# A change to a kernel

A Trainium2 kernel in raw Bass. Each change is traced through the code before it is run; then its result is given, and at the end why.

## The inputs

From the reference program:

~~~python
kernel_name = 'mk_xattn_ffn_d1_seqx_r4_0f6130'
~~~

The reference program's inputs, by name, type and shape:

~~~text
x: float32 [64, 128, 256]
ctx_768: float32 [64, 128, 192]
mask_BxS2_bk0: bool [64, 128]
L0_xattn_ln_x_g: float32 [192]
L0_xattn_ln_x_b: float32 [192]
L0_xattn_ln_l_g: float32 [256]
L0_xattn_ln_l_b: float32 [256]
L0_xattn_qn_g: float32 [64]
L0_xattn_kn_g: float32 [64]
L0_xattn_Wq: float32 [256, 256]
L0_xattn_Wkv: float32 [512, 192]
L0_xattn_Wlkv: float32 [512, 256]
L0_xattn_Wo: float32 [256, 256]
L0_xattn_bo: float32 [256]
L0_ffn_router_weight: float32 [32, 256]
L0_ffn_router_bias: float32 [32]
L0_ffn_gate_w: float32 [32, 128, 256]
L0_ffn_up_w: float32 [32, 128, 256]
L0_ffn_down_w: float32 [32, 256, 128]
L0_ffn_shared_gate_w: float32 [256, 256]
L0_ffn_shared_up_w: float32 [256, 256]
L0_ffn_shared_down_w: float32 [256, 256]
~~~

## The kernel

This version passes the check below. Parts that the changes do not touch are left out, as marked.

~~~python
import concourse.bass as bass
from concourse import mybir
from contextlib import ExitStack
P = 128
NB, D, DC = 64, 256, 192
H, DH = 4, 64
E, I, TOPK, NG = 32, 128, 4, 4
UNITS = NB // 2
T = NB * P
ROW = D + 2
TILES = (T * TOPK + E * (P - 1)) // P
SLOTS = 8
# ... lines 13 to 16 left out
LN_EPS, RMS_EPS = 1e-5, 1e-8
SCALE, ROUTE_SCALE = DH ** -0.5, 2.5
NEG = 1e30
BIG = 3e38
NOWHERE = T * TOPK + 7
class Unit:
    def __init__(self, i, par):
        self.i, self.par = i, par
        self.n = 2 * i + par
    def __add__(self, d):
        q, r = divmod(self.par + d, 2)
        return Unit(self.i + q, r)
    def exists(self):
        return not isinstance(self.n, int) or 0 <= self.n < UNITS
def ge(eng, sem, value):
    if isinstance(value, int) and value <= 0:
        return
    eng.wait_ge(sem, value)
def upto(value, cap):
    return min(value, cap) if isinstance(value, int) else value
def at(start, n):
    return slice(start, start + n) if isinstance(start, int) else bass.ds(start, n)
def steps_of_phase_a(eng, step, peeled=4):
    for s in range(4):
        step(Unit(s // 2, s % 2))
    with eng.Fori(2, (UNITS + 2 - peeled) // 2) as i:
        step(Unit(i, 0))
        step(Unit(i, 1))
    for s in range(UNITS + 2 - peeled, UNITS + 2):
        step(Unit(s // 2, s % 2))
def steps_of_phase_c(eng, step):
    for s in range(2):
        step(Unit(0, s))
    with eng.Fori(1, UNITS // 2 - 1) as i:
        step(Unit(i, 0))
# ... lines 52 to 65 stand in the diff
    ALU, ACT, AX = mybir.AluOpType, mybir.ActivationFunctionType, mybir.AxisListType.X
    lists = nc.dram_tensor("lists", [TILES * P, ROW], fp32).ap()
    expert_out = nc.dram_tensor("expert_out", [T * TOPK, D], fp32).ap()
    tile_table = nc.dram_tensor("tile_table", [NPT * P], i32).ap()
    with ExitStack() as c:
        def sb(name, shape, dt=fp32):
            return c.enter_context(nc.sbuf_tensor(name, shape, dt))
        def pb(name, shape):
            return c.enter_context(nc.psum_tensor(name, shape, fp32))
        def sem(name):
            return c.enter_context(nc.semaphore(name))
        x1 = sb("x1", [P, NB, D])
        mr = sb("mr", [P, NB, 2])
# ... lines 79 to 104 left out
        sq = part(2, 3 * D)
# ... lines 106 to 114 left out
        vv = part(4 * 2, H, DH + 1)
        wj = part(2, TOPK, E)
        assert used[0] <= E * 3 * D
        w_gu = arena[:, 0:E * 2 * D].rearrange("p (e k n) -> p e k n", e=E, k=2)
        w_dn = arena[:, E * 2 * D:E * 3 * D].rearrange("p (e n) -> p e n", e=E)
        pay = sb("pay", [P, 4, TOPK, ROW])
        mask_u8 = sb("mask_u8", [1, 2, 2, P], u8)
        mask_row = sb("mask_row", [1, 2, 2, 2, 2 * P], bf16)
        ones_row = sb("ones_row", [1, P], bf16)
        ones_sq = sb("ones_sq", [P, P], bf16)
        tri = sb("tri", [P, P], bf16)
        gl, bl = sb("gl", [P, 2]), sb("bl", [P, 2])
        gx, bx = sb("gx", [P, 2]), sb("bx", [P, 2])
        gqk = sb("gqk", [P, 3])
# ... lines 129 to 139 stand in the diff
        sc = sb("sc", [P, 2, E])
        sfc = sb("sfc", [P, 2, E])
        g8 = sb("g8", [P, 2, NG, 8])
        gs = sb("gs", [P, 2, 10])
        gr = sb("gr", [P, 2, 10])
        m8 = sb("m8", [P, 2, 8])
        gm = sb("gm", [P, 2, NG])
        t36 = sb("t36", [P, 2, 36])
# ... lines 148 to 150 left out
        wts = sb("wts", [P, 2, E])
        wsum = sb("wsum", [P, 2])
        before = sb("before", [P, 2, E], bf16)
# ... lines 154 to 157 left out
        new = sb("new", [P, 1, E])
# ... lines 159 to 163 left out
        history = sb("history", [P, UNITS, E])
        code = sb("code", [P, 2, E])
        code2 = sb("code2", [P, 2, E])
        c8 = sb("c8", [P, 2, 8])
        w4 = sb("w4", [P, 2, TOPK])
        slot = sb("slot", [P, 2, 2, TOPK], i32)
        place = sb("place", [P, 2, TOPK], i32)
# ... lines 171 to 175 left out
        hist_j = sb("hist_j", [P, UNITS * E], bf16)
# ... lines 177 to 183 left out
        made = sem("made")
# ... lines 185 to 187 left out
        hats, xhat = sem("hats"), sem("xhat")
# ... lines 189 to 192 left out
        sq_full, ss_done, scaled = sem("sq_full"), sem("ss_done"), [sem("scaled0"), sem("scaled1")]
        s_full, m_done, exp_done = sem("s_full"), sem("m_done"), sem("exp_done")
        pt_full, pt_ev = sem("pt_full"), sem("pt_ev")
        pv_full, on_done, ot_full, ot_ev = sem("pv_full"), sem("on_done"), sem("ot_full"), sem("ot_ev")
        y_full, y_done = sem("y_full"), sem("y_done")
        pay_x, lg_full, lg_exp = sem("pay_x"), sem("lg_full"), sem("lg_exp")
        ch_done, pos_full = sem("ch_done"), sem("pos_full")
        before_done = sem("before_done")
# ... lines 201 to 207 stand in the diff
        table_made = sem("table_made")
        table_out, table_in = sem("table_out"), sem("table_in")
        dB = sem("dB")
        blank = [sem("blank0"), sem("blank1")]
        blank_start = sem("blank_start")
        weights_e = sem("weights_e")
        rows = pay.rearrange("p a k n -> p (a k) n")
        xs = [rows[:, n, :] for n in range(SLOTS)]
# ... lines 216 to 232 left out
        sd_full, dC, dD, res_done = sem("sd_full"), sem("dC"), sem("dD"), sem("res_done")
        stored = [sem("stored0"), sem("stored1")]
        block = c.enter_context(nc.Block())
        def apart(eng, sem, value):
            if isinstance(value, int):
                return ge(eng, sem, value)
            value = eng.to_reg(value)
            eng.wait_ge(made, MADE)
# ... lines 241 to 247 stand in the diff
            return 16 * (t // SLOTS) if isinstance(t, int) else 16 // SLOTS * (t - n)
        def rsqrt(link, y, v, g, t):
            link(nc.vector.tensor_scalar(g.bitcast(i32), v.bitcast(i32), -0.5, float(0x5f3759df), ALU.mult, ALU.add))
            link(nc.vector.tensor_tensor(t, g, g, ALU.mult))
            link(nc.vector.tensor_tensor(t, t, v, ALU.mult))
            link(nc.vector.scalar_tensor_tensor(t, t, -10.0 / 3.0, t, ALU.add, ALU.mult))
            link(nc.vector.scalar_tensor_tensor(g, t, 5.0, g, ALU.add, ALU.mult))
            link(nc.vector.scalar_tensor_tensor(t, g, -27.0 / 1024.0, g, ALU.mult, ALU.mult))
            link(nc.vector.tensor_tensor(t, t, v, ALU.mult))
            link(nc.vector.scalar_tensor_tensor(y, t, 9.0 / 16.0, g, ALU.add, ALU.mult))
        def col(v, a, b):
            return v[a:b].rearrange("(p o) -> p o", o=1)
        def wide(v):
            return v.rearrange("(a n) -> a n", a=1).to_broadcast([P, v.shape[0]])
        er = arena[:, 0:2 * 2 * TOPK * D].rearrange("p (a j k n) -> p a j k n", a=2, j=2, k=TOPK)
        used[0] = 2 * 2 * TOPK * D
# ... lines 264 to 269 left out
        def _(sp):
            for dst, src in (
# ... lines 272 to 280 left out
                (gqk[0:DH, 1:2], col(qn_g, 0, DH)), (gqk[DH:P, 1:2], col(qn_g, 0, DH)),
                (gqk[0:DH, 2:3], col(kn_g, 0, DH)), (gqk[DH:P, 2:3], col(kn_g, 0, DH)),
# ... lines 283 to 286 left out
            ):
                sp.dma_start(dst, src).then_inc(consts, 16)
            def load(u):
                apart(sp, hats, u.n - 1)
                apart(sp, mask_ready, u.n - 1)
                sp.dma_start(x1[:, at(2 * u.n, 2), :],
                             x[at(2 * u.n, 2)].rearrange("j p n -> p j n")).then_inc(loaded[u.par], 16)
                sp.dma_start(c_in[:, u.par], ctx[at(2 * u.n, 2)].rearrange("j p n -> p j n"))\
                  .then_inc(loaded[u.par], 16)
                sp.dma_start(mask_u8[0:1, u.par], mask[0:1, at(2 * u.n, 2), :])\
                  .then_inc(loaded[u.par], 16)
            def blank_pages(at_page, n, signal):
                for m in range(0, n, FILL):
                    sp.dma_start(lists[at((at_page + m) * P, FILL * P), :].rearrange("(k p) n -> p k n", p=P),
                                 pad[:, :, :]).then_inc(signal, 16)
            def blank_unit(u):
                apart(sp, blank[u.par], BLANK_UNIT * u.i)
                blank_pages(2 * TOPK * u.n + E, 2 * TOPK, blank[u.par])
            def step(s):
                if (s + 3).exists():
                    load(s + 3)
                if s.exists():
                    blank_unit(s)
            load(Unit(0, 0))
            load(Unit(0, 1))
            sp.wait_ge(made, MADE)
            blank_pages(0, E, blank_start)
            load(Unit(1, 0))
# ... lines 315 to 320 stand in the diff
            sp.dma_start(w_dn, down).then_inc(weights_e, 16)
            sp.wait_ge(table_made, 1)
            sp.dma_start(tile_table.rearrange("(c p) -> p c", p=P), tab_pc[:, :]).then_inc(table_out, 16)
            sp.wait_ge(table_out, 16)
            sp.dma_start(tab[0:1, :], tile_table.rearrange("(a n) -> a n", a=1)).then_inc(table_in, 16)
            sp.wait_ge(table_in, 16)
            sp.wait_ge(scat[0], 16 * 8 * UNITS // 2)
            sp.wait_ge(scat[1], 16 * 8 * UNITS // 2)
            for par in range(2):
                sp.wait_ge(blank[par], BLANK_UNIT * UNITS // 2)
            def load_tile(t, n):
                if not (isinstance(t, int) and t < SLOTS):
                    apart(sp, xst_full, t - SLOTS + 1)
                    apart(sp, dest_kept, t - SLOTS + 1)
                sp.dma_start(xs[n], lists[at(t * P, P), :]).then_inc(xs_in[n], 16)
            for n in range(SLOTS):
                load_tile(n, n)
            with sp.Fori(SLOTS, TILES - SLOTS + 1, SLOTS) as t:
                for n in range(SLOTS):
                    load_tile(t + n, n)
            for n in range(SLOTS):
                sp.wait_ge(y_out[n], 16 * (TILES // SLOTS))
            sp.wait_ge(dn_full, TILES)
            er_d = expert_out.rearrange("(b p k) n -> p b k n", p=P, k=TOPK)
            out_d = out.rearrange("b p n -> p b n")
            def load_er(u):
                apart(sp, dC, u.n - 1)
                sp.dma_start(er[:, u.par], er_d[:, at(2 * u.n, 2)]).then_inc(er_in[u.par], 16)
# ... lines 349 to 352 left out
            with sp.Fori(2, UNITS // 2) as i:
# ... lines 354 to 356 left out
        def _(pool):
            pool.memset(ident[:, :], 0.0).then_inc(q3, 1)
            pool.memset(tri[:, :], 0.0).then_inc(q3, 1)
            pool.memset(ones_sq[:, :], 1.0).then_inc(made, 1)
            pool.memset(ones_row[:, :], 1.0).then_inc(made, 1)
            pool.memset(ones_e[:, :], 1.0).then_inc(made, 1)
            pool.memset(mask_row[:, :, :, :, :], 0.0).then_inc(q3, 1)
            pool.memset(vv[:, :, :, :], 1.0).then_inc(made, 1)
            pool.memset(before[:, :, :], 0.0).then_inc(made, 1)
            pool.memset(gs[:, :, :], BIG).then_inc(made, 1)
            pool.memset(t36[:, :, :], BIG).then_inc(made, 1)
# ... lines 368 to 373 stand in the diff
                      allow_small_or_imprecise_dtypes=True).then_inc(made, 1)
            pool.iota(place[:, :, :], pattern=[[P * TOPK, 2], [1, TOPK]], base=0,
                      channel_multiplier=TOPK).then_inc(made, 1)
            pool.wait_ge(q3, 3)
            pool.affine_select(out=ident[:, :], in_=ident[:, :], compare_op=ALU.not_equal, fill=1.0,
                               base=0, pattern=[[-1, P]], channel_multiplier=1).then_inc(made, 1)
            pool.affine_select(out=tri[:, :], in_=tri[:, :], compare_op=ALU.is_ge, fill=1.0,
                               base=0, pattern=[[-1, P]], channel_multiplier=1).then_inc(made, 1)
            pool.wait_ge(made, MADE)
            def mask_bias(u):
                apart(pool, loaded[u.par], 48 * (u.i + 1))
                apart(pool, s_full, 2 * (u.n - 1))
                pool.tensor_scalar(mask_row[0:1, u.par, :, 0, 0:P], mask_u8[0:1, u.par], NEG, -NEG,
# ... lines 387 to 401 stand in the diff
                link(pool.tensor_scalar(t, h, -10.0 / 3.0, None, ALU.add))
                link(pool.tensor_tensor(t, t, h, ALU.mult))
                link(pool.tensor_scalar(t, t, 5.0, None, ALU.add))
                link(pool.tensor_tensor(g, t, g, ALU.mult))
# ... lines 406 to 415 stand in the diff
            def add_bias(u):
                apart(pool, hats, u.n + 1)
                xu = x1[:, at(2 * u.n, 2), :]
                pool.tensor_tensor(xu, xu, bo_b[:, :].rearrange("p (o n) -> p o n", o=1).to_broadcast([P, 2, D]),
                                   ALU.add).then_inc(biased, 1)
            def places(u):
                apart(pool, pay_x, 2 * u.n + 2)
                apart(pool, placed, 2 * u.n)
                pool.tensor_copy(pay[:, 2 * u.par:2 * u.par + 2, :, D + 1:ROW].bitcast(i32),
                                 place[:, :, :].rearrange("p j (k o) -> p j k o", o=1)).then_inc(placed, 1)
# ... lines 426 to 432 stand in the diff
                apart(pool, blank[u.par], BLANK_UNIT * (u.i + 1))
                for j in range(2):
                    for k in range(TOPK):
                        pool.indirect_dma_start(
# ... lines 437 to 442 stand in the diff
                    add_bias(s + 2)
                if (s + -2).exists():
                    places(s + -2)
# ... lines 446 to 454 stand in the diff
            steps_of_phase_a(pool, step)
            def keep_dest(t, n):
                apart(pool, xs_in[n], arrived(t, n))
                apart(pool, y_out[n], left(t, n))
                pool.tensor_copy(dest[:, n, :], xs[n][:, D:ROW].bitcast(i32)).then_inc(dest_kept, 1)
            def scatter_tile(t, n):
                apart(pool, dest_kept, t + 1)
                apart(pool, yy_done, t + 1)
                pool.indirect_dma_start(
                    expert_out, bass.IndirectOffsetOnAxis(ap=dest[:, n, 1:2], axis=0),
                    yy[n], None, bounds_check=T * TOPK - 1, oob_is_err=False).then_inc(y_out[n], 16)
# ... lines 466 to 476 left out
        def _(pe):
            pe.wait_ge(consts, 16 * CONSTS)
            pe.wait_ge(made, MADE)
            def turn_inputs(u):
# ... lines 481 to 487 left out
                pe.wait_ge(hats, u.n + 1)
# ... lines 489 to 493 left out
            def turn_n1(u):
                pe.wait_ge(pay_x, 2 * u.n + 2)
                pe.wait_ge(e_x, upto(u.n + 3, UNITS))
                pe.wait_ge(e_k, upto(2 * u.n + 4, NB))
                ge(pe, e_n, u.n)
                for j in range(2):
                    for k in range(2):
                        m = pe.transpose(ps[0][:, k * D + j * P:k * D + (j + 1) * P],
                                         pay[:, 2 * u.par + j, 0, k * P:(k + 1) * P], ident[:, :])
# ... lines 503 to 528 left out
            def turn_k(u, j):
                bank = ps[1 - j]
                pe.wait_ge(scaled[j], u.n + 1)
# ... lines 532 to 547 left out
            def scores(u, j):
# ... lines 549 to 555 left out
                for ch in range(2):
                    for r in range(2):
                        rows = slice(r * DH, (r + 1) * DH)
# ... lines 559 to 569 left out
            def mix_values(u, j):
# ... lines 571 to 574 left out
                for g in range(H):
                    h = 2 * (g % 2) + g // 2
                    for key in range(2):
                        m = pe.matmul(psO[:, g * (DH + 1):(g + 1) * (DH + 1)],
# ... lines 579 to 587 left out
            def out_proj(u, j):
                b = 2 * u.n + j
                pe.wait_ge(ot_ev, b + 1)
                pe.wait_ge(pb_free, upto(2 * u.n + 4, NB))
# ... lines 592 to 594 left out
            def logits(u):
                pe.wait_ge(e_n, u.n + 1)
                ge(pe, ranks_read, u.n)
                pe.wait_ge(pc_free, upto(2 * u.n + 6, NB))
# ... lines 599 to 603 left out
            def positions(u):
                pe.wait_ge(ch_done, u.n + 1)
                pe.wait_ge(lg_exp, upto(u.n + 1, UNITS))
                pe.wait_ge(pc_free, upto(2 * u.n + 8, NB))
# ... lines 608 to 665 left out
            pe.wait_ge(rows_ready, UNITS)
# ... lines 667 to 684 left out
            def down_proj(t, n, e):
                pe.wait_ge(hh_done, t + 1)
                ge(pe, yy_done, t - 1)
                pe.matmul(dbank[n % 2][:, 0:D], hh[:, n % 4, :],
                          w_dn[:, at(e, 1), :].rearrange("p a n -> p (a n)"), start=True, stop=True)\
                  .then_inc(dn_full, 1)
            def expert(t):
                return pe.value_load(tab[0:1, at(t, 1)], min_val=0, max_val=E - 1)
# ... lines 693 to 700 left out
            with pe.Fori(SLOTS, TILES - 2 * SLOTS + 1, SLOTS) as t:
                pe.load(now_regs, tab[0:1, at(t - 1, SLOTS)])
# ... lines 703 to 743 left out
                if (s + 1).exists():
                    shared_turn(s + 1)
                if s.exists():
                    shared_up(s, 1)
            shared_turn(Unit(0, 0))
            steps_of_phase_c(pe, step)
        @block.scalar
        def _(act):
# ... lines 752 to 758 stand in the diff
                                       ACT.Identity, bias=nb[:, j:j + 1], scale=ra[:, j:j + 1])
                a.then_inc(xhat, 1)
                ge(act, t_c, u.n)
                for j in range(2):
                    a = act.activation(c_hat[:, j, :], c_in[:, u.par, j, :],
                                       ACT.Identity, bias=nb[:, 2 + j:3 + j], scale=ra[:, 2 + j:3 + j])
# ... lines 765 to 771 stand in the diff
            def inputs(u):
                act.wait_ge(t_x, u.n + 1)
                ge(act, pc_full, 2 * u.n)
                for k in range(2):
                    a = act.activation(lnT[:, k, :], ps[0][:, k * D:(k + 1) * D], ACT.Identity,
                                       bias=bl[:, k:k + 1], scale=gl[:, k:k + 1])
                a.then_inc(e_x, 1)
                act.wait_ge(t_c, u.n + 1)
# ... lines 780 to 782 left out
            def projected_q(u, j):
                b = 2 * u.n + j
                act.wait_ge(pa_full, b + 1)
                ge(act, ss_done, b - 1)
                act.activation(sq[:, j, 0:2 * D], ps[2][:, :], ACT.Square)
                ge(act, scaled[j], u.n)
                act.activation(raw[:, j, 0:2 * D], ps[2][:, :], ACT.Copy).then_inc(pa_free, 1)
            def projected_kv(u, j):
                b = 2 * u.n + j
                act.wait_ge(pb_full, b + 1)
                act.activation(sq[:, j, 2 * D:3 * D], ps[3][:, 0:D], ACT.Square).then_inc(sq_full, 1)
                act.activation(raw[:, j, 2 * D:3 * D], ps[3][:, 0:D], ACT.Copy)
                ge(act, pv_full, 2 * u.n - 3 + j)
                act.activation(vv[:, 4 * u.par + 2 * j, :, 0:DH],
                               ps[3][:, D:2 * D].rearrange("p (h d) -> p h d", d=DH), ACT.Copy).then_inc(pb_free, 1)
                act.wait_ge(pc_full, b + 1)
                act.activation(vv[:, 4 * u.par + 2 * j + 1, :, 0:DH],
                               ps[4][:, 0:D].rearrange("p (h d) -> p h d", d=DH), ACT.Copy).then_inc(pc_free, 1)
# ... lines 801 to 838 left out
            def step(s):
# ... lines 840 to 842 left out
                if a.exists():
                    projected_q(a, 0)
                    projected_kv(a, 0)
# ... lines 846 to 849 left out
                if a.exists():
                    projected_q(a, 1)
# ... lines 852 to 855 left out
                if a.exists():
                    projected_kv(a, 1)
# ... lines 858 to 868 left out
                if a.exists():
                    k_copy(a, 1)
                if cc.exists():
                    logit_exp(cc)
                if a.exists():
                    q_copy(a)
                if (s + 2).exists():
                    inputs(s + 2)
            act.wait_ge(gains, 2)
            normalise(Unit(0, 0))
            inputs(Unit(0, 0))
            normalise(Unit(0, 1))
            for j in range(2):
                projected_q(Unit(0, 0), j)
                projected_kv(Unit(0, 0), j)
            k_copy(Unit(0, 0), 0)
            k_copy(Unit(0, 0), 1)
            q_copy(Unit(0, 0))
            inputs(Unit(0, 1))
            steps_of_phase_a(act, step)
            act.wait_ge(table_in, 16)
            act.wait_ge(weights_e, 16 * 5)
            def rows_copy(t, n, e):
                act.wait_ge(xst_full, t + 1)
                ge(act, gu_full, t - 1)
                act.activation(xsT[:, n % 2, :], ps[n % 2][:, 0:D], ACT.Copy).then_inc(xst_ev, 1)
                act.activation(w_now[n % 2], w_gu[:, at(e, 1)].rearrange("p a k n -> p (a k) n"), ACT.Copy)\
# ... lines 896 to 900 left out
            def expert(t):
                return act.value_load(tab[0:1, at(t, 1)], min_val=0, max_val=E - 1)
# ... lines 903 to 908 left out
            with act.Fori(SLOTS, TILES - 2 * SLOTS + 1, SLOTS) as t:
                act.load(next_regs, tab[0:1, at(t + 2, SLOTS)])
# ... lines 911 to 928 left out
            def store(u):
                act.wait_ge(res_done, 2 * u.n + 2)
                act.dma_start(out_d[:, at(2 * u.n, 2), :], res[:, u.par]).then_inc(stored[u.par], 16)
# ... lines 932 to 942 left out
            for s in stored:
                act.wait_ge(s, 16 * UNITS // 2)
        @block.vector
        def _(dve):
            dve.wait_ge(consts, 16 * CONSTS)
            dve.wait_ge(made, MADE)
            def chain(order, per_unit, u):
                n = [0]
                def link(ins, before_plain=False):
                    n[0] += 1
                    ins.then_inc(order, 1)
                    (apart if before_plain else ge)(dve, order, per_unit * u.n + n[0])
                return link, n
            dve.tensor_tensor(gqk[:, 0:1], gqk[:, 1:2], gqk[:, 2:3], ALU.mult).then_inc(gains, 1)
            dve.wait_ge(gains, 1)
            dve.tensor_scalar(gqk[:, 0:1], gqk[:, 0:1], SCALE, None, ALU.mult).then_inc(gains, 1)
            dve.wait_ge(gains, 2)
            def parts_of(run):
                return run.exists(), (run + -3).exists()
            def input_statistics(run):
                apart(dve, loaded[run.par], 48 * (run.i + 1))
                for j in range(2):
                    dve.bn_stats(stats[:, j, :], x1[:, at(2 * run.n + j, 1), :].rearrange("p a n -> p (a n)"))
                    m = dve.bn_stats(stats[:, 2 + j, :], c_in[:, run.par, j, :])
                m.then_inc(dI, 1)
            def x1_statistics(run):
                link, n = chain(dN, N_LINKS, run)
                new, old = parts_of(run)
                if old:
                    u = run + -3
                    apart(dve, y_done, 2 * u.n + 2)
                    for j in range(2):
                        m = dve.bn_stats(stats[:, 4 + j, :], x1[:, at(2 * u.n + j, 1), :].rearrange("p a n -> p (a n)"))
                    link(m, True)
                else:
                    link(dve.bn_stats(stats[:, 4, :], c_in[:, run.par, 0, :]), True)
                if new:
                    apart(dve, dI, run.n + 1)
# ... lines 981 to 1010 stand in the diff
                ge(dve, exp_done, b - 1)
                dve.tensor_reduce(nmax[:, j, :], psS[:, :, :, :].rearrange("p r k n -> p (r k) n"), AX, ALU.max,
                                  negate=True).then_inc(m_done, 1)
            def normalise_o(u, j):
                b = 2 * u.n + j
                dve.wait_ge(pv_full, b + 1)
                ge(dve, ot_full, b)
                o = psO[:, 0:H * (DH + 1)].rearrange("p (g d) -> p g d", d=DH + 1)
                dve.reciprocal(rden[:, :], o[:, :, DH]).then_inc(dS, 1)
                dve.wait_ge(dS, b + 1)
                dve.tensor_tensor(o_n.rearrange("p (k r d) -> p r k d", k=2, r=2),
                                  o[:, :, 0:DH].rearrange("p (r k) d -> p r k d", k=2),
                                  rden[:, :].rearrange("p (r k o) -> p r k o", k=2, o=1).to_broadcast([P, 2, 2, DH]),
                                  ALU.mult).then_inc(on_done, 1)
            def residual(u, j):
                b = 2 * u.n + j
                dve.wait_ge(y_full, b + 1)
                dve.wait_ge(biased, u.n + 1)
                xb = x1[:, at(b, 1), :].rearrange("p a n -> p (a n)")
# ... lines 1030 to 1039 stand in the diff
                dve.tensor_tensor(*scaling(1), ALU.mult).then_inc(scaled[1], 1)
            def choose_groups(u):
                link, n = chain(dR, R_LINKS, u)
                dve.wait_ge(lg_exp, u.n + 1)
                link(dve.tensor_scalar(esc[:, :, :], esc[:, :, :], 1.0, None, ALU.add))
                link(dve.reciprocal(sc[:, :, :], esc[:, :, :]))
                link(dve.tensor_tensor(sfc[:, :, :], sc[:, :, :], rb_b[:, :, :].to_broadcast([P, 2, E]), ALU.add), True)
                for j in range(2):
                    for g in range(NG):
                        m = dve.max(g8[:, j, g, :], sfc[:, j, 8 * g:8 * g + 8])
                link(m)
                link(dve.tensor_tensor(gs[:, :, 0:NG], g8[:, :, :, 0], g8[:, :, :, 1], ALU.add), True)
# ... lines 1052 to 1058 left out
            def choose_experts(u):
                link, n = chain(dR, R_LINKS, u)
                n[0] = G_LINKS
                for j in range(2):
                    m = dve.tensor_tensor(t36[:, j, 0:E].rearrange("p (g e) -> p g e", g=NG),
                                          sfc[:, j, :].rearrange("p (g e) -> p g e", g=NG),
                                          gm[:, j, :].rearrange("p (g o) -> p g o", o=1).to_broadcast([P, NG, E // NG]),
                                          ALU.mult)
# ... lines 1067 to 1069 left out
                link(m, True)
                for j in range(2):
                    m = dve.match_replace(r36[:, j, :], n8[:, j, :], t36[:, j, :], -BIG)
                link(m)
                ge(dve, pos_full, u.n)
                link(dve.tensor_tensor(chosen[:, u.par], r36[:, :, 0:E], t36[:, :, 0:E], ALU.not_equal))
                dve.tensor_tensor(before[:, 1 - u.par, :], before[:, u.par, :], chosen[:, u.par, 0, :], ALU.add)\
                   .then_inc(ch_done, 1)
# ... lines 1078 to 1086 stand in the diff
                rank = ps[4][:, D + 2 * E:D + 4 * E].rearrange("p (j e) -> p j e", j=2)
                both = [P, 2, E]
                dve.tensor_tensor(later[:, :, :], rank, kept[:, :, :].to_broadcast(both), ALU.is_ge)
                dve.scalar_tensor_tensor(code[:, :, :], rank, 1.0, off[:, :, :].to_broadcast(both), ALU.add, ALU.add)
                dve.tensor_scalar(need_i[:, :], ps[4][:, D + 4 * E:D + 5 * E], float(P - 1), None, ALU.add)\
                   .then_inc(ranks_read, 1)
            def assign(u):
                link, n = chain(dR, R_LINKS, u)
# ... lines 1095 to 1102 stand in the diff
                link(dve.tensor_tensor(delta[:, :, :], off_n[:, :, :], off[:, :, :], ALU.subtract))
                dve.tensor_tensor(later[:, :, :], later[:, :, :], delta[:, :, :].to_broadcast(both), ALU.mult)
                link(dve.scalar_tensor_tensor(moved[:, :, :], new[:, :, :], 0.0, delta[:, :, :], ALU.is_gt, ALU.mult))
                dve.tensor_tensor(code[:, :, :], code[:, :, :], later[:, :, :], ALU.add)
                dve.tensor_tensor(off[:, :, :], off[:, :, :], moved[:, :, :], ALU.add)
                dve.tensor_copy(kept[:, :, :], need[:, :, :])
                link(dve.tensor_copy(history[:, at(u.n, 1), :], given[:, u.par:u.par + 1, :]))
                link(dve.tensor_tensor(code2[:, :, :], code[:, :, :], chosen[:, u.par], ALU.mult), True)
                for j in range(2):
                    m = dve.max(c8[:, j, :], code2[:, j, :])
                link(m)
                for j in range(2):
                    for k in range(TOPK):
# ... lines 1116 to 1127 stand in the diff
                run = s + 2
                if s.exists():
# ... lines 1130 to 1136 stand in the diff
                    choose_groups(r)
                if s.exists():
                    maxima(s, 1)
                if r.exists():
                    choose_experts(r)
                if a.exists():
                    square_sums(a, 1)
                if s.exists():
                    normalise_o(s, 0)
# ... lines 1146 to 1150 left out
                    residual(s, 0)
                    normalise_o(s, 1)
                if (s + 3).exists():
                    input_statistics(s + 3)
                if r.exists():
                    assign(r)
                if s.exists():
                    residual(s, 1)
# ... lines 1159 to 1165 stand in the diff
            scale_second(Unit(0, 0))
            steps_of_phase_a(dve, step, peeled=6)
            for q in range(NPT):
                m = dve.tensor_scalar(hist_j[:, :], history[:, :, :].rearrange("p u e -> p (u e)"), first[:, q:q + 1],
                                      0.0, ALU.is_le, ALU.add, accum_out=page_e[:, q:q + 1])
                m.then_inc(dB, 1)
                dve.wait_ge(dB, q + 1)
            dve.tensor_copy(page_i[:, :], page_e[:, :]).then_inc(dB, 1)
            dve.wait_ge(dB, NPT + 1)
            dve.tensor_scalar(tab_pc[:, :], page_i[:, :], E - 1, None, ALU.bitwise_and).then_inc(table_made, 1)
            def hidden(t, n):
                dve.wait_ge(sg_done, t + 1)
                ge(dve, dn_full, t - 3)
                dve.tensor_tensor(hh[:, n % 4, :], sg[:, n % 4, :], ps[2 + n % 2][:, P:2 * P], ALU.mult)\
                   .then_inc(hh_done, 1)
            dbank = [psS[:, 0].rearrange("p a n -> p (a n)"), psS[:, 1].rearrange("p a n -> p (a n)")]
            def weigh_result(t, n):
# ... lines 1183 to 1185 left out
                dve.tensor_scalar(yy[n], dbank[n % 2][:, 0:D], dest[:, n, 0:1].bitcast(fp32), None, ALU.mult)\
# ... lines 1187 to 1198 left out
            def norm_again(u):
                ge(dve, nt_full, u.n - 1)
                for j in range(2):
                    b = at(2 * u.n + j, 1)
                    m = dve.tensor_scalar(n1h[:, u.par, j, :], x1[:, b, :].rearrange("p a n -> p (a n)"),
                                          mr[:, b, 0:1].rearrange("p a n -> p (a n)"),
                                          mr[:, b, 1:2].rearrange("p a n -> p (a n)"), ALU.subtract, ALU.mult)
                m.then_inc(nh, 1)
            def shared_hidden(u, mm):
                dve.wait_ge(ssg_done, 2 * u.n + mm + 1)
                ge(dve, sd_full, 2 * (u.n - 1))
                dve.tensor_tensor(shh[:, u.par, mm, :], shs[:, u.par, mm, :], ps[2 + 2 * mm][:, 0:D], ALU.mult)\
                   .then_inc(sh_done, 1)
            def sum_rows(u):
                dve.wait_ge(er_in[u.par], 16 * (u.i + 1))
                dve.tensor_tensor(e2, er[:, u.par, :, 0:2, :], er[:, u.par, :, 2:4, :], ALU.add).then_inc(dC, 1)
                dve.wait_ge(dC, u.n + 1)
                dve.tensor_tensor(esum, e2[:, :, 0, :], e2[:, :, 1, :], ALU.add).then_inc(dD, 1)
                dve.wait_ge(dD, 2 * u.n + 1)
                ge(dve, stored[u.par], 16 * u.i)
                dve.tensor_tensor(res[:, u.par], esum, x1[:, at(2 * u.n, 2), :], ALU.add).then_inc(dD, 1)
                dve.wait_ge(dD, 2 * u.n + 2)
            def add_shared(u):
                for j in range(2):
                    dve.wait_ge(sd_full, 2 * u.n + j + 1)
                    dve.tensor_tensor(res[:, u.par, j, :], res[:, u.par, j, :], dbank[j][:, 0:D], ALU.add)\
# ... lines 1225 to 1269 left out
~~~

## The check

Each version is built for the chip and then run in the instruction-level simulator with its race detector on. The run must end, and the outputs must be finite and agree with the reference within bounds. A version can fail by a data race, a semaphore race, a deadlock, NaN or inf, wrong values, a read of memory that it has not written, or a refusal by the build. The simulator fills memory that was never written with NaN and refuses most reads of bytes that still belong to an earlier tile.

## Change 1, to the kernel above

~~~diff
--- before.py
+++ after.py
@@ -52,14 +52,13 @@
         step(Unit(i, 1))
     for s in range(UNITS - 2, UNITS + 1):
         step(Unit(s // 2, s % 2))
-RSQRT_STEPS = 8
-N_LINKS = 4 + RSQRT_STEPS
-G_LINKS, C_LINKS, R_LINKS = 8, 16, 26
-H_LINKS = 12
-K_LINKS = 1 + RSQRT_STEPS
+N_LINKS = 2
+G_LINKS, C_LINKS, R_LINKS = 8, 13, 23
+K_LINKS = 9
+V_LINKS = 13
 BLANK_UNIT = 16 * 2 * TOPK // FILL
 CONSTS = 23
-MADE = 16
+MADE = 17
 def build(nc, x, ctx, mask, ln_x_g, ln_x_b, ln_l_g, ln_l_b, qn_g, kn_g, wq, wkv, wlkv, wo, bo,
           rw, rb, gate, up, down, sgate, sup, sdown, out):
     fp32, bf16, i32, u8 = mybir.dt.float32, mybir.dt.bfloat16, mybir.dt.int32, mybir.dt.uint8
@@ -129,11 +128,11 @@
         bo_b = sb("bo_b", [P, D])
         rb_b = sb("rb_b", [P, 1, E])
         stats = sb("stats", [P, 6, 6])
-        mv = sb("mv", [P, 6, 2])
-        va, ra, nb = sb("va", [P, 6]), sb("ra", [P, 6]), sb("nb", [P, 6])
-        ss, rq = sb("ss", [P, 24]), sb("rq", [P, 24])
-        ry, rt = sb("ry", [P, 6]), sb("rt", [P, 6])
-        hy, ky = sb("hy", [P, 3, 12]), sb("ky", [P, 2, 12])
+        mv, nm = sb("mv", [P, 6, 2]), sb("nm", [P, 6])
+        var0, dev0 = sb("var0", [P, 18]), sb("dev0", [P, 18])
+        ra, nb = dev0[:, 0:6], sb("nb", [P, 6])
+        var1, dev1 = sb("var1", [P, 12]), sb("dev1", [P, 12])
+        hy, ky = sb("hy", [P, 3, 18]), sb("ky", [P, 2, 12])
         nmax = sb("nmax", [P, 2, H])
         rden = sb("rden", [P, H])
         esc = sb("esc", [P, 2, E])
@@ -201,7 +200,8 @@
         rows_ready = sem("rows_ready")
         scat = [sem("scat0"), sem("scat1")]
         dI, dK, dN, dR, dS = sem("dI"), sem("dK"), sem("dN"), sem("dR"), sem("dS")
-        q3, qH = sem("q3"), sem("qH")
+        q3, qV, weighed = sem("q3"), sem("qV"), sem("weighed")
+        var_ready = sem("var_ready")
         placed = sem("placed")
         biased = sem("biased")
         ranks_read = sem("ranks_read")
@@ -241,7 +241,7 @@
             eng.wait_ge(sem, value)
         def scaling(j):
             return (nqk[:, j, :].rearrange("p (g d) -> p g d", d=DH), raw[:, j, :].rearrange("p (g d) -> p g d", d=DH),
-                    rq[:, 12 * j:12 * j + 12].rearrange("p (g o) -> p g o", o=1).to_broadcast([P, 12, DH]))
+                    (dev1[:, :] if j else dev0[:, 6:18]).rearrange("p (g o) -> p g o", o=1).to_broadcast([P, 12, DH]))
         def arrived(t, n):
             return 16 * (t // SLOTS + 1) if isinstance(t, int) else 16 // SLOTS * (t - n) + 16
         def left(t, n):
@@ -315,6 +315,7 @@
             steps_of_phase_a(sp, step, peeled=6)
             sp.wait_ge(y_done, NB)
             sp.wait_ge(rows_ready, UNITS)
+            sp.wait_ge(weighed, UNITS)
             for k in range(2):
                 for which, w in ((0, gate), (1, up)):
                     sp.dma_start(w_gu[:, :, k, which * I:(which + 1) * I], w[:, k]).then_inc(weights_e, 16)
@@ -368,6 +369,7 @@
             pool.memset(pad[:, :, 0:D + 1], 0.0).then_inc(made, 1)
             pool.memset(pad[:, :, D + 1:ROW].bitcast(i32), NOWHERE).then_inc(made, 1)
             pool.memset(kept[:, :, :], 0.0).then_inc(made, 1)
+            pool.memset(var0[:, :], 1.0).then_inc(made, 1)
             pool.memset(off[:, :, :], 0.0).then_inc(made, 1)
             pool.memset(given[:, :, :], 0.0).then_inc(made, 1)
             pool.iota(first[:, :], pattern=[[P * P, NPT]], base=0, channel_multiplier=P,
@@ -387,15 +389,18 @@
                                    ALU.mult, ALU.add)
                 pool.tensor_scalar(mask_row[0:1, u.par, :, 1, 0:P], mask_u8[0:1, u.par], NEG, -NEG,
                                    ALU.mult, ALU.add).then_inc(mask_ready, 1)
-            def head_norms(u):
-                v, g, h, t, y = ss[:, 0:12], hy[:, 0, :], hy[:, 1, :], hy[:, 2, :], rq[:, 0:12]
+            def deviations(run):
+                v, g, h, t = var0[:, :], hy[:, 0, :], hy[:, 1, :], hy[:, 2, :]
+                a, u = run + -1, run + -3
                 n = [0]
                 def link(ins):
                     n[0] += 1
-                    ins.then_inc(qH, 1)
-                    apart(pool, qH, H_LINKS * u.n + n[0])
-                apart(pool, ss_done, 2 * u.n + 1)
-                link(pool.tensor_scalar(v, v, 1.0 / DH, RMS_EPS * RMS_EPS, ALU.mult, ALU.max))
+                    ins.then_inc(qV, 1)
+                    apart(pool, qV, V_LINKS * run.n + n[0])
+                apart(pool, var_ready, run.n + 1)
+                if a.exists():
+                    apart(pool, ss_done, 2 * a.n + 1)
+                link(pool.tensor_scalar(v[:, 6:18], v[:, 6:18], 1.0 / DH, RMS_EPS * RMS_EPS, ALU.mult, ALU.max))
                 link(pool.tensor_scalar(g.bitcast(i32), v.bitcast(i32), -0.5, float(0x5f3759df), ALU.mult, ALU.add))
                 link(pool.tensor_tensor(h, g, g, ALU.mult))
                 link(pool.tensor_tensor(h, h, v, ALU.mult))
@@ -406,10 +411,15 @@
                 link(pool.tensor_tensor(h, g, g, ALU.mult))
                 link(pool.tensor_tensor(h, h, v, ALU.mult))
                 link(pool.tensor_scalar(h, h, -27.0 / 1024.0, 9.0 / 16.0, ALU.mult, ALU.add))
-                link(pool.tensor_tensor(y, h, g, ALU.mult))
-                assert n[0] == H_LINKS
+                apart(pool, hats, upto(run.n, UNITS))
+                apart(pool, pay_x, 2 * u.n)
+                apart(pool, scaled[0], upto(run.n - 1, UNITS))
+                link(pool.tensor_tensor(dev0[:, :], h, g, ALU.mult))
+                if u.exists():
+                    pool.tensor_copy(mr[:, at(2 * u.n, 2), 1:2], ra[:, 4:6].rearrange("p (j o) -> p j o", o=1))
+                link(pool.tensor_tensor(nb[:, :], nm[:, :], ra, ALU.mult))
+                assert n[0] == V_LINKS
             def scale_first(u):
-                head_norms(u)
                 apart(pool, pb_free, 2 * u.n + 1)
                 apart(pool, t_q, u.n)
                 pool.tensor_tensor(*scaling(0), ALU.mult).then_inc(scaled[0], 1)
@@ -426,7 +436,14 @@
                 apart(pool, placed, 2 * u.n + 1)
                 pool.tensor_scalar(place[:, :, :], place[:, :, :], float(2 * P * TOPK), None, ALU.add)\
                     .then_inc(placed, 1)
+            def weights(u):
+                apart(pool, dR, R_LINKS * (u.n + 1))
+                pool.tensor_tensor(pay[:, 2 * u.par:2 * u.par + 2, :, D:D + 1],
+                                   w4[:, :, :].rearrange("p j (k o) -> p j k o", o=1),
+                                   wsum[:, :].rearrange("p (j k o) -> p j k o", k=1, o=1).to_broadcast([P, 2, TOPK, 1]),
+                                   ALU.mult).then_inc(weighed, 1)
             def scatter(u):
+                apart(pool, weighed, u.n + 1)
                 apart(pool, rows_ready, u.n + 1)
                 if isinstance(u.n, int) and u.n == 0:
                     pool.wait_ge(blank_start, 16 * E // FILL)
@@ -437,6 +454,9 @@
                             lists, bass.IndirectOffsetOnAxis(ap=slot[:, u.par, j, k:k + 1], axis=0),
                             pay[:, 2 * u.par + j, k, :], None).then_inc(scat[u.par], 16)
             def step(s):
+                run = s + 2
+                if run.exists() or (s + -1).exists():
+                    deviations(run)
                 if (s + 1).exists():
                     scale_first(s + 1)
                 if (s + 2).exists():
@@ -446,9 +466,12 @@
                 if (s + 2).exists():
                     mask_bias(s + 2)
                 if (s + -2).exists():
+                    weights(s + -2)
                     scatter(s + -2)
             mask_bias(Unit(0, 0))
             mask_bias(Unit(0, 1))
+            deviations(Unit(0, 0))
+            deviations(Unit(0, 1))
             scale_first(Unit(0, 0))
             add_bias(Unit(0, 0))
             add_bias(Unit(0, 1))
@@ -752,7 +775,7 @@
             act.wait_ge(consts, 16 * CONSTS)
             act.wait_ge(made, MADE)
             def normalise(u):
-                act.wait_ge(dN, N_LINKS * (u.n + 1))
+                act.wait_ge(qV, V_LINKS * (u.n + 1))
                 ge(act, t_x, u.n)
                 for j in range(2):
                     a = act.activation(x_hat[:, j, :], x1[:, at(2 * u.n + j, 1), :].rearrange("p a n -> p (a n)"),
@@ -765,7 +788,7 @@
                 a.then_inc(hats, 1)
             def rows_to_scatter(u, j):
                 if j == 0:
-                    act.wait_ge(dN, N_LINKS * (u.n + 4))
+                    act.wait_ge(qV, V_LINKS * (u.n + 4))
                     ge(act, scat[u.par], 128 * u.i)
                 act.activation(pay[:, 2 * u.par + j, :, 0:D], x1[:, at(2 * u.n + j, 1), :].to_broadcast([P, TOPK, D]),
                                ACT.Identity, bias=nb[:, 4 + j:5 + j], scale=ra[:, 4 + j:5 + j]).then_inc(pay_x, 1)
@@ -981,30 +1004,26 @@
                 for j in range(0 if new else 4, 6 if old else 4):
                     m = dve.bn_aggr(mv[:, j, :], stats[:, j, :])
                 link(m)
-            def deviations(run):
-                link, n = chain(dN, N_LINKS, run)
-                n[0] = 2
+            def variances(run):
                 new, old = parts_of(run)
+                ge(dve, qV, V_LINKS * run.n)
                 if new:
-                    dve.tensor_scalar(va[:, 0:2], mv[:, 0:2, 1], 1.0 + LN_EPS, LN_EPS * LN_EPS, ALU.mult, ALU.add)
+                    dve.tensor_scalar(var0[:, 0:2], mv[:, 0:2, 1], 1.0 + LN_EPS, LN_EPS * LN_EPS, ALU.mult, ALU.add)
                 lo, hi = 2 if new else 4, 6 if old else 4
-                link(dve.tensor_scalar(va[:, lo:hi], mv[:, lo:hi, 1], LN_EPS, None, ALU.add))
-                lo = 0 if new else 4
-                ge(dve, hats, upto(run.n, UNITS))
-                ge(dve, pay_x, 2 * (run.n - 3))
-                rsqrt(link, ra[:, lo:hi], va[:, lo:hi], ry[:, lo:hi], rt[:, lo:hi])
+                dve.tensor_scalar(var0[:, lo:hi], mv[:, lo:hi, 1], LN_EPS, None, ALU.add)
                 if old:
                     u = run + -3
                     dve.tensor_copy(mr[:, at(2 * u.n, 2), 0:1], mv[:, 4:6, 0:1])
-                    dve.tensor_copy(mr[:, at(2 * u.n, 2), 1:2], ra[:, 4:6].rearrange("p (j o) -> p j o", o=1))
-                link(dve.scalar_tensor_tensor(nb[:, lo:hi], mv[:, lo:hi, 0], -1.0, ra[:, lo:hi], ALU.mult, ALU.mult))
-                assert n[0] == N_LINKS
+                dve.tensor_scalar(nm[:, 0:hi], mv[:, 0:hi, 0], -1.0, None, ALU.mult).then_inc(var_ready, 1)
             def square_sums(u, j):
                 b = 2 * u.n + j
                 dve.wait_ge(sq_full, b + 1)
-                ge(dve, scaled[j], u.n)
-                dve.tensor_reduce(ss[:, 12 * j:12 * j + 12], sq[:, j, :].rearrange("p (g d) -> p g d", d=DH), AX, ALU.add)\
-                   .then_inc(ss_done, 1)
+                if j == 0:
+                    ge(dve, qV, V_LINKS * (u.n + 1))
+                else:
+                    ge(dve, scaled[1], u.n)
+                dve.tensor_reduce(var1[:, :] if j else var0[:, 6:18], sq[:, j, :].rearrange("p (g d) -> p g d", d=DH),
+                                  AX, ALU.add).then_inc(ss_done, 1)
             def maxima(u, j):
                 b = 2 * u.n + j
                 dve.wait_ge(s_full, b + 1)
@@ -1030,10 +1049,10 @@
                 dve.tensor_tensor(xb, xb, ps[2 + j][:, 0:D], ALU.add).then_inc(y_done, 1)
             def scale_second(u):
                 link, n = chain(dK, K_LINKS, u)
-                v = ss[:, 12:24]
+                v = var1[:, :]
                 dve.wait_ge(ss_done, 2 * u.n + 2)
                 link(dve.tensor_scalar(v, v, 1.0 / DH, RMS_EPS * RMS_EPS, ALU.mult, ALU.max))
-                rsqrt(link, rq[:, 12:24], v, ky[:, 0, :], ky[:, 1, :])
+                rsqrt(link, dev1[:, :], v, ky[:, 0, :], ky[:, 1, :])
                 assert n[0] == K_LINKS
                 dve.wait_ge(pb_free, 2 * u.n + 2)
                 ge(dve, t_q, u.n)
@@ -1078,9 +1097,6 @@
                 link(dve.tensor_tensor(wts[:, :, :], chosen[:, u.par], sc[:, :, :], ALU.mult))
                 dve.tensor_tensor(before[:, 1 - u.par, :], before[:, 1 - u.par, :], chosen[:, u.par, 1, :], ALU.add)\
                    .then_inc(before_done, 1)
-                link(dve.tensor_reduce(wsum[:, :], wts[:, :, :], AX, ALU.add))
-                link(dve.tensor_scalar(wsum[:, :], wsum[:, :], 1e-20, None, ALU.add))
-                link(dve.reciprocal(wsum[:, :], wsum[:, :]))
                 assert n[0] == C_LINKS, n[0]
             def read_ranks(u):
                 dve.wait_ge(pos_full, u.n + 1)
@@ -1095,8 +1111,12 @@
                 n[0] = C_LINKS
                 both = [P, 2, E]
                 dve.wait_ge(ranks_read, u.n + 1)
+                ge(dve, weighed, u.n)
+                dve.tensor_reduce(wsum[:, :], wts[:, :, :], AX, ALU.add)
                 link(dve.tensor_scalar(need[:, 0, :], need_i[:, :], 7, 7, ALU.logical_shift_right, ALU.logical_shift_left))
+                dve.tensor_scalar(wsum[:, :], wsum[:, :], 1e-20, 1.0 / ROUTE_SCALE, ALU.add, ALU.mult)
                 link(dve.tensor_tensor(new[:, :, :], need[:, :, :], kept[:, :, :], ALU.subtract))
+                dve.reciprocal(wsum[:, :], wsum[:, :])
                 link(dve.tensor_tensor_scan(given[:, u.par, :], ones_e[:, :], new[:, 0, :],
                                             given[:, 1 - u.par, E - 1:E], ALU.mult, ALU.add))
                 link(dve.tensor_tensor(off_n[:, :, :], given[:, u.par:u.par + 1, :], need[:, :, :], ALU.subtract))
@@ -1116,12 +1136,7 @@
                         m = dve.scalar_tensor_tensor(wj[:, j, k, :], code2[:, j, :], c8[:, j, k:k + 1], wts[:, j, :],
                                                      ALU.is_equal, ALU.mult, accum_out=w4[:, j, k:k + 1])
                 link(m)
-                dve.tensor_scalar(slot[:, u.par], c8[:, :, 0:TOPK], -1.0, None, ALU.add)
-                for j in range(2):
-                    m = dve.tensor_scalar(pay[:, 2 * u.par + j, :, D:D + 1],
-                                          w4[:, j, :].rearrange("p (k o) -> p k o", o=1), wsum[:, j:j + 1], ROUTE_SCALE,
-                                          ALU.mult, ALU.mult)
-                m.then_inc(rows_ready, 1)
+                dve.tensor_scalar(slot[:, u.par], c8[:, :, 0:TOPK], -1.0, None, ALU.add).then_inc(rows_ready, 1)
                 assert n[0] == R_LINKS, n[0]
             def step(s):
                 a, r = s + 1, s + -2
@@ -1130,7 +1145,7 @@
                     maxima(s, 0)
                 if any(parts_of(run)):
                     x1_statistics(run)
-                    deviations(run)
+                    variances(run)
                 if a.exists():
                     square_sums(a, 0)
                 if r.exists():
@@ -1159,7 +1174,7 @@
             for par in range(2):
                 input_statistics(Unit(0, par))
                 x1_statistics(Unit(0, par))
-                deviations(Unit(0, par))
+                variances(Unit(0, par))
             input_statistics(Unit(1, 0))
             for j in range(2):
                 square_sums(Unit(0, 0), j)
~~~

### Trace

1. Hunks, in order.
 - Constants: `N_LINKS` 12 to 2, `C_LINKS` 13, `R_LINKS` 23, new `K_LINKS = 9` and `V_LINKS = 13`, `MADE` 17.
 - Buffers: `va`, `ss`, `rq`, `ry`, `rt` go. `nm [P,6]`, `var0`/`dev0 [P,18]` and `var1`/`dev1 [P,12]` come, `ra` becomes `dev0[:,0:6]`, and `hy` widens to 18.
 - Semaphores: `qV`, `weighed` and `var_ready` replace `qH`.
 - `scaling`: reads `dev1` or `dev0[:,6:18]`.
 - SP: waits `weighed` before the weights load into the arena.
 - Pool: memset of `var0`; `head_norms` becomes `deviations(run)`; new `weights(u)`; step calls both and the prologue calls `deviations`.
 - ACT: `normalise` and `rows_to_scatter` wait on `qV`.
 - DVE: `deviations` becomes `variances`; `square_sums` waits change; the weight-sum ops move to `assign`; the `pay` weight column leaves DVE.

2. `MADE`: one memset with `.then_inc(made, 1)` is added, and the constant rises by 1. The two agree.

3. `V_LINKS`: scale 1, magic 2, `g*g` 3, `h*v` 4, the four printed lines 5 to 8, `g*g` 9, `h*v` 10, `tensor_scalar` 11, `dev0` 12, `nb` 13. The assert holds. `K_LINKS` is 1 + 8 = 9.

4. `R_LINKS`: `assign` links `need`, `new`, `given`, `off_n`, `delta`, `moved`, `history`, `code2`, the max, and the `w4` accumulation. That is 10, and 13 + 10 = 23. `C_LINKS` falls by the three removed links, 16 to 13.

5. Weight arithmetic: `wsum` becomes (sum + 1e-20)/2.5, then its reciprocal, so `w4 * wsum` is 2.5*w4/sum as before. Are the unlinked `wsum` ops ordered? Between reduce and scale stands the link of `need`, a wait on a later instruction of the in-order DVE queue. Between scale and reciprocal stands the link of `new`. `weights(u)` waits `dR >= 23(u.n+1)`, later than the reciprocal. The next rewrite waits `weighed >= u.n`. That closes `wsum` and `w4`.

6. The old DVE wait on `pay_x` is gone. Can `slot[:, u.par]` be rewritten under unit u-2's scatter? `turn_n1(u)` waits `pay_x >= 2u.n+2`, and the ACT writer of that page waits `scat[u.par] >= 128*u.i`. `choose_groups(u)` waits `lg_exp >= u.n+1`, which follows the logits. The chain through the partly hidden logits code is plausible, and it decides nothing below.

7. First-read check of the new names, run 0 (`Unit(0,0)`). `parts_of` gives new = True, and old = `Unit(-2,1)`, whose n = -3 does not exist. In `variances`, lo = 2 and hi = 4. Written are `var0[:,0:2]`, `var0[:,2:4]`, and `nm[:, 0:hi]` = `nm[:,0:4]`. Pool reads all of `var0`, whose columns 4:6 and 6:18 hold 1.0 from the memset, so `dev0` is finite everywhere. All 18 columns of `hy` are written before they are read.

8. Who writes `nm[:,4:6]` before Pool reads it? The only writer of the new name is the `variances` line, and it reaches column 6 only with old, first at run 3. No memset names `nm`; the added one covers only `var0`. Yet Pool issues `link(pool.tensor_tensor(nb[:, :], nm[:, :], ra, ALU.mult))` over all six columns at run 0. The two tail columns are memory never written, NaN in the simulator. Their product lands in `nb[:,4:6]`, which ACT first uses after run 3 rewrites it, so no final output would carry it. The read itself is still one of unwritten bytes.

9. Does Pool reach that instruction at run 0? `var_ready >= 1` comes after the first `variances`. `a = Unit(-1,1)` has n = -1, so there is no `ss_done` wait. The waits on `hats` 0, `pay_x` 0 and `scaled[0]` -1 vanish in `ge`, which `apart` calls for integers. Pool therefore runs links 1 to 13 and performs the read.

10. Prologue ordering, run 1 (`Unit(0,1)`). Pool's `a = run + -1` is `Unit(0,0)`, which exists, so Pool waits `ss_done >= 1` before any link of this run. `ss_done` comes from DVE `square_sums(Unit(0,0), 0)`, which waits `sq_full >= 1`. That comes from ACT `projected_kv(Unit(0,0), 0)`. ACT's printed prologue is `normalise(Unit(0,0))`, `inputs(Unit(0,0))`, `normalise(Unit(0,1))`, and only then the projections. `normalise(Unit(0,1))` now waits `qV >= 26`, which needs Pool's run 1. Is there another source for 26? Run 0 gives 13 and nothing else increments `qV`. ACT waits on Pool, Pool on DVE, DVE on ACT: a closed cycle, certain on every schedule. The old wait was on `dN`, raised by DVE without any square sum, so it did not close.

11. Which is met first? ACT has to pass `normalise(Unit(0,0))`, which waits `qV >= 13`. That value exists only once link 13 of run 0 has completed, and link 13 is the `nb` multiply reading `nm[:,4:6]`. The unwritten read therefore always precedes the stall.

12. Remaining places. In the steady state (step s), `variances(s+2)` and `square_sums(s+1, 0)` both wait `qV >= 13(s+2)`, which is Pool's previous step, so the values match. `mr` is copied from `ra` before Pool's next write of `dev0`. `weights(u)` follows `places`, and `placed` follows `pay_x`, so the page is free. `weights(u)` uses SBUF operands only, so the bar on PSUM does not keep it off Pool. Space hardly changes.

13. Weighing. Two faults are certain: the run 0 multiply reads two never-written columns of `nm`, and the prologue then closes a wait cycle at run 1. The first comes earlier on every schedule, so the forecast is a stop for an unwritten read. A hang is the likely result if the simulator lets that NaN go by.

Verdict before the run: it reads memory that it has not written, or goes out of bounds (chance of passing: 2 in 100).

### Result

The version read memory that it had not written, or went out of bounds.

~~~text
RuntimeError: Attempt to read data for sbuf tensor nm (id: 28) accessed memory that's partially uninitialized
~~~

## Trying a fix

Step 8 found this read: the message's `nm` is the `[P, 6]` tile whose columns 4:6 only run 3 writes, while link 13 reads all six. A repair must define them; the cycle of step 10 needs `normalise(Unit(0, 1))` behind the first projections.

~~~diff
--- before.py
+++ after.py
@@ -59,5 +59,5 @@
 BLANK_UNIT = 16 * 2 * TOPK // FILL
 CONSTS = 23
-MADE = 17
+MADE = 18
 def build(nc, x, ctx, mask, ln_x_g, ln_x_b, ln_l_g, ln_l_b, qn_g, kn_g, wq, wkv, wlkv, wo, bo,
           rw, rb, gate, up, down, sgate, sup, sdown, out):
@@ -371,4 +371,5 @@
             pool.memset(kept[:, :, :], 0.0).then_inc(made, 1)
             pool.memset(var0[:, :], 1.0).then_inc(made, 1)
+            pool.memset(nm[:, :], 0.0).then_inc(made, 1)
             pool.memset(off[:, :, :], 0.0).then_inc(made, 1)
             pool.memset(given[:, :, :], 0.0).then_inc(made, 1)
@@ -901,8 +902,8 @@
             normalise(Unit(0, 0))
             inputs(Unit(0, 0))
-            normalise(Unit(0, 1))
             for j in range(2):
                 projected_q(Unit(0, 0), j)
                 projected_kv(Unit(0, 0), j)
+            normalise(Unit(0, 1))
             k_copy(Unit(0, 0), 0)
             k_copy(Unit(0, 0), 1)
~~~

The memset fills `nm` before DVE passes `made`, and `MADE` rises with it. ACT now raises `sq_full` before it waits for `qV >= 26`, so run 1 can finish. PE's left-out prologue likely turns unit 1 only after `turn_k(Unit(0, 0), 1)`, because both use `ps[0]` and ACT reads them in that order. The main risk is the left-out part of ACT's step: a `normalise(s + 2)` ahead of `projected_kv(a, 0)` there would close the same cycle. Chance of passing: 72 in 100.

The patched version passed the check.

The pass confirms the two repairs together, the memset with its count and the move, with neither tested alone; the patched version was not run on a chip. The cycle is cured; for `nm` the memset only makes the read legal and changes no used result. The move orders more than the cycle needs, by the code: `projected_kv(Unit(0, 0), 0)` already raises `sq_full` to 1. "only run 3 writes" is false: every run from 3 on with old does. "A repair must define them" is too strict: a multiply that stops at the columns written so far would also avoid the read. PE's order was guessed at left-out lines.

## Why change 1 failed

The deciding rule is the stated check's: a `tensor_tensor`'s read of SBUF that nothing has written is refused, whether or not its result is used. The old multiply was protected by stopping at `lo:hi`.

On a chip this read would do no harm, by the code: ACT first uses `nb[:,4:6]` in `rows_to_scatter`, after `qV` reaches 52.

The second fault's rule is that an engine must not wait for work which depends on what it issues later. That cycle would hang a chip too (not run).

The trace in hindsight. The forecast was right, and by the true cause. Step 8 decided it, with step 9 showing that Pool gets there at run 0. Step 11 put the read before the stall, and the result agrees. A false detail stands in step 9: "`pay_x` 0". With `u = run + -3` the argument `2 * u.n` is -6; `ge` drops it all the same. Step 1 calls `K_LINKS = 9` new, but the name was there before with the same value, `1 + RSQRT_STEPS`. The cycle of step 10 was not reached by the failing run, but the code supports it, and the patched version no longer has it. Step 6 leaned on left-out logits code; the pass of the patched version shows no fault there, in the simulator only.

To carry over. When per-range operations on a tensor are merged into one full-width operation, check every column of each input for a writer before the first trip. When work moves to another engine, check that no wait now depends on work its own engine issues later, the prologue included.
